# A change to a kernel

A Trainium2 kernel in raw Bass. Each change is traced through the code before it is run; then its result is given, and at the end why.

## The inputs

The reference program's inputs, by name, type and shape:

~~~text
x: float32 [6250, 128]
src: int32 [206250]
dst: int32 [206250]
edge_type_9: int32 [206250]
L0_gnn_W: float32 [128, 128]
L0_gnn_b: float32 [128]
L1_gnn_W_msg: float32 [128, 128]
L1_gnn_b_msg: float32 [128]
L1_gnn_edge_embed: float32 [9, 128]
L1_gnn_W_ih: float32 [384, 128]
L1_gnn_W_hh: float32 [384, 128]
L1_gnn_b_ih: float32 [384]
L1_gnn_b_hh: float32 [384]
~~~

## The kernel

This version passes the check below. Parts that the changes do not touch are left out, as marked.

~~~python
import numpy as np
from contextlib import ExitStack, contextmanager
import concourse.bass as bass
from concourse import mybir
F32, F16, I32, I16 = mybir.dt.float32, mybir.dt.float16, mybir.dt.int32, mybir.dt.int16
ALU = mybir.AluOpType
ACT = mybir.ActivationFunctionType
AX = mybir.AxisListType.X
N, D, E, TYPES = 6250, 128, 206250, 9
LO = 125
BLOCKS = N // LO
EPS = 1e-5
CH = 250
CHUNKS = N // CH
CB = CH // LO
WIN = 2
CHWIN = CH // WIN
WINDOWS = N // WIN
EDGES_MAX = 128
TA, TB = 3, 3
SLOTS = BLOCKS + TB
WCOLS = WIN * SLOTS
BATCH = 25
BATCHES = CHWIN // BATCH
BANKW = 4
UNIT = 2 * BANKW
# ... lines 27 to 32 stand in the diff
STEPS = CHUNKS // SB
# ... lines 34 to 45 stand in the diff
sum_in0 sum_in1 gadded0 gadded1 gindex0 gindex1 grows0 grows1 gsums0 gsums1 gdiag0 gdiag1 gacross0 gacross1
# ... lines 47 to 52 left out
        self.eng, self.sem, self.base, self.k = eng, sem, 0, 0
    def did(self, ins):
        ins.then_inc(self.sem, 1)
        self.k += 1
        return ins
    def wait(self, but=0):
        self.eng.wait_ge(self.sem, self.base + self.k - but)
    @contextmanager
    def loop(self, i, times, steps):
        before = self.base + self.k
        self.base, self.k = before + steps * i, 0
        yield
        assert self.k == steps, (self.k, steps)
        self.base, self.k = before + steps * times, 0
def over_chunks(eng, body, chain=None, steps=0, first=1, last=0):
# ... lines 68 to 81 left out
def over_tiles(eng, body, chain=None, steps=0):
    body(0)
    with eng.Fori(0, PARTE - 1) as i:
# ... lines 85 to 87 left out
        else:
            body(i + 1)
# ... lines 90 to 96 stand in the diff
        return sems[name]
    def sb(name, shape, dt):
        return ctx.enter_context(nc.sbuf_tensor(name, shape, dt))
    def dram(name, shape, dt):
        return nc.dram_tensor(name, shape, dt).ap()
    with ctx:
        adj_d = dram("adjacency", (CHUNKS, 128, SLOTS * CH), F16)
        table_d = dram("rows", (N, D), F32)
        sum_d = [dram(f"row_sums{L}", (N + LO, D), F32) for L in range(2)]
# ... lines 106 to 116 left out
        HOT = 128 + WCOLS
        work = sb("work", [128, BATCH * HOT], F32)
# ... lines 119 to 121 left out
        typehot = hot[:, :, :, LO - BLOCKS:HOT].rearrange("p s k (m h) -> p s k m h", h=SLOTS)[:, :, :, :, BLOCKS:SLOTS]
# ... lines 123 to 135 stand in the diff
        ident = sb("ident", [128, 128], F32)
        identh = sb("identh", [128, 128], F16)
        zeroh = sb("zeroh", [128, 512], F16)
        ghot = sb("ghot", [128, 192], F16)
        ones = sb("ones", [128, 128], F32)
        thr = sb("thr", [128, CHUNKS], F32)
        thr16 = work[:, 0:(WINDOWS + 1) // 2].bitcast(I16)[:, 0:WINDOWS]
        heads_i = sb("heads_i", [LO, HPART], I32)
# ... lines 144 to 146 left out
        row = sb("row", [128, CHUNKS], F32)
# ... lines 148 to 156 stand in the diff
        flag_i = sb("flag_i", [1, 1], I32)
# ... lines 158 to 174 left out
        gsc = sb("gsc", [128, D], F32)
        ginv = sb("ginv", [128, 1], F32)
# ... lines 177 to 185 left out
        second = ring32[:, SLOTS * CH // 2:SLOTS * CH]
        cand = second[:, 0:CHUNKS * HLEN].rearrange("p (g n) -> p g n", g=CHUNKS)
# ... lines 188 to 194 stand in the diff
            if len(shape) > 1:
                a = a.rearrange("p (a b) -> p a b", a=shape[0])
            return a, at + n
        emb_sb, at = carve(work, (WINDOWS + 1) // 2, TYPES, D)
        sq, at = carve(work, at, D)
        gtmp, at = carve(work, at, D)
        late = work
        x1s, at = carve(late, 2048, CB, D)
        h1s, at = carve(late, at, CB, D)
        tbs, at = carve(late, at, CB, D)
        rz, at = carve(late, at, 2, CH)
        aggr, at = carve(late, at, CH)
        hst, at = carve(late, at, CH)
        msgs, at = carve(late, at, CH)
        nin, at = carve(late, at, CH)
        nn, at = carve(late, at, CH)
        hnew, at = carve(late, at, CH)
        ps = ctx.enter_context(nc.psum_tensor("ps", [128, 8, 512], F32))
        psD = [ps[:, k, 0:CH] for k in range(2)]
        psX = ps[0:LO, 2, 0:CB * D].rearrange("p (b f) -> p b f", f=D)
        psT = ps[:, 3, 0:CH]
        psM = ps[0:LO, 4, 0:CB * D].rearrange("p (b f) -> p b f", f=D)
        psRZ = ps[:, 2, :].rearrange("p (a n) -> p a n", a=2)[:, :, 0:CH]
# ... lines 218 to 233 stand in the diff
        cut = lambda k, n: gbuf[:, 128 * k:128 * k + n]
        rows_in, erows_in, diag, same, lower, sums, before = (cut(k, 128) for k in range(7))
# ... lines 236 to 239 left out
        sum_in = cut(9, 256).rearrange("p (b f) -> p b f", f=D)
# ... lines 241 to 253 stand in the diff
            sp.dma_start(raw_dst[LO - 1:LO, 0:PARTE], dst.rearrange("(p n) -> p n", p=LO)[LO - 1:LO, :])\
# ... lines 255 to 273 left out
            act.wait_ge(sem("sq_sum"), 1)
# ... lines 275 to 285 left out
        def prepare_tensor(pe):
            pe.wait_ge(sem("consts"), 1)
            for m in range(STEPS):
                pe.wait_ge(sem("compared"), m + 1)
                for g in range(SB):
                    for j in range(HPART):
                        last = pe.matmul(psCnt[m][:, g:g + 1],
# ... lines 293 to 306 stand in the diff
            gp.memset(ident[:, :], 0.0).then_inc(sem("g0"), 1)
            gp.memset(zeroh[:, :], 0.0)
# ... lines 309 to 315 stand in the diff
            gp.iota(iota_t[:, 1:1 + WIN, :], [[TB, WIN], [1, TB]], base=0, channel_multiplier=0,
                    allow_small_or_imprecise_dtypes=True)
            gp.wait_ge(sem("g0"), 2)
            gp.tensor_copy(identh[:, :], ident[:, :]).then_inc(sem("consts"), 1)
            def elements(a):
                return a.rearrange("(a n) -> a n", a=1)
            def candidates(m):
                gp.wait_ge(sem(f"rows_i{m}"), 1)
                for g in range(SB * m, SB * (m + 1)):
# ... lines 325 to 343 stand in the diff
            ch.did(v.tensor_scalar(row[P, at], psCnt[m], -1.0, 0.0, ALU.add, ALU.max))
            ch.wait()
            ch.did(v.tensor_scalar(row[P, at], row[P, at], float(HLEN), None, ALU.mult))
            ch.wait()
            v.tensor_copy(row_i[P, at], row[P, at]).then_inc(sem(f"rows_i{m}"), 1)
        def search_runs(v, ch, m):
            P, at = slice(0, LO), slice(SB * m, SB * (m + 1))
            v.wait_ge(sem(f"cand_in{m}"), 16 * SB)
            ch.did(v.tensor_tensor(below[P, :, :], cand[P, at, :], spread(thr[P, at], [LO, SB, HLEN]), ALU.is_lt))
            ch.wait()
            ch.did(v.tensor_reduce(cnt[P, at], below[P, :, :], AX, ALU.add))
            ch.wait()
            ch.did(v.tensor_tensor(run0[P, at], row[P, at], cnt[P, at], ALU.add))
            ch.wait()
# ... lines 358 to 419 stand in the diff
            v.wait_ge(sem("heads_in"), 16)
            ch.did(v.tensor_copy(heads[:, :], heads_i[:, :]))
            v.wait_ge(sem("thresholds"), 1)
            ch.wait()
            def compare(m):
                if m >= 2:
                    v.wait_ge(sem("counted"), m - 1)
                for j in range(HPART):
                    last = v.tensor_scalar(compared[P, m % 2, j, :], thr16[P, SW * m:SW * (m + 1)],
                                           heads[P, j:j + 1], None, ALU.is_gt)
                last.then_inc(sem("compared"), 1)
            compare(0)
            compare(1)
# ... lines 433 to 448 stand in the diff
            v.wait_ge(sem("sq_sum"), 1)
# ... lines 450 to 469 left out
            v.tensor_tensor(embh[:, 1, :], embs[:, :], embh[:, 0, :], ALU.subtract).then_inc(sem("scaled"), 1)
            v.wait_ge(sem("g_col"), 1)
# ... lines 472 to 478 left out
        def check_sorted(v, ch):
            P = slice(0, LO)
            v.wait_ge(sem("dst_in"), 32)
            ch.did(v.tensor_tensor(unsorted[P, :], raw_dst[P, 1:PARTE + 1], raw_dst[P, 0:PARTE], ALU.is_lt))
            ch.wait()
# ... lines 484 to 500 stand in the diff
            with v.Fori(0, n) as i:
                with ch.loop(i, n, 2 * (1 + WIN) * BATCHES):
                    build_vector(v, 2 * i + PEEL, 1, ch)
# ... lines 504 to 510 stand in the diff
            build_vector(v, CHUNKS - 1, 0, ch)
# ... lines 512 to 518 stand in the diff
        def blocks(n):
# ... lines 520 to 522 left out
        def post0_tensor(pe, n, t):
            if t == 0:
                positive(pe, sem("x1"), n)
                pe.wait_ge(sem("aggr"), n + 1)
                for j in range(CB):
                    last = pe.matmul(psX[:, j, :], aggr[:, LO * j:LO * (j + 1)], w0_sb[:, :], start=True, stop=True)
                last.then_inc(sem("psX"), 1)
            if t == 1:
                positive(pe, sem("hst"), n)
                pe.wait_ge(sem("h1"), n + 1)
                for j in range(CB):
                    last = pe.transpose(psT[:, LO * j:LO * (j + 1)], h1s[0:LO, j, :], ident[0:LO, 0:LO])
                last.then_inc(sem("psT"), 1)
            if t == 2:
                positive(pe, sem("tbs"), n)
                pe.wait_ge(sem("hst"), n + 1)
# ... lines 539 to 549 stand in the diff
            positive(act, sem("psT"), n)
            for j in range(CB):
                last = act.activation(h1s[P, j, :], x1s[P, j, :], ACT.Relu, bias=pnm[P, j:j + 1],
                                      scale=prs[P, j:j + 1])
            last.then_inc(sem("h1"), 1)
            act.wait_ge(sem("psT"), n + 1)
            positive(act, sem("psM"), n)
            positive(act, sem("h1T"), n)
            act.activation(hst[:, :], psT, ACT.Copy).then_inc(sem("hst"), 1)
            if split:
                act.wait_ge(sem("tbs"), n + 1)
                act.activation(tabv[1][P, blocks(q), 0, :], tbs[P, :, :], ACT.Copy).then_inc(sem("tab_hi"), 1)
        def post0_gpsimd(gp, n, q, split):
            gp.wait_ge(sem("x1"), n + 1)
            gp.tensor_copy(x_sb[0:LO, blocks(q), :], x1s[0:LO, :, :]).then_inc(sem("x1_kept"), 1)
            gp.wait_ge(sem("hst"), n + 1)
# ... lines 566 to 572 left out
            v.wait_ge(sem("psX"), n + 1)
            positive(v, sem("h1"), n)
            positive(v, sem("x1_kept"), n)
            v.tensor_tensor(x1s[P, :, :], psX, x_sb[P, blocks(q), :], ALU.add).then_inc(sem("x1"), 1)
            v.wait_ge(sem("x1"), n + 1)
# ... lines 578 to 587 left out
             .then_inc(sem("pvar"), 1)
            v.wait_ge(sem("pstd"), n + 1)
# ... lines 590 to 592 left out
            v.wait_ge(sem("psM"), n + 1)
            spent(n)
            v.tensor_tensor(tbs[P, :, :], psM, bm_sb[P, :].unsqueeze(1).broadcast_to([LO, CB, D]), ALU.add)\
             .then_inc(sem("tbs"), 1)
        def post1_tensor(pe, n, q, t):
            if t == 0:
                pe.wait_ge(sem("msg"), n + 1)
# ... lines 600 to 609 left out
            if t == 1:
                pe.wait_ge(sem("hnew"), n + 1)
                positive(pe, sem("result"), n)
# ... lines 613 to 622 stand in the diff
                last = act.activation(rz[:, a, :], psRZ[:, a, :], ACT.Sigmoid, bias=bg[:, a:a + 1])
            last.then_inc(sem("rz"), 1)
            act.wait_ge(sem("nin"), n + 1)
            act.activation(nn[:, :], nin[:, :], ACT.Tanh, bias=bg_i[:, 2:3]).then_inc(sem("nn"), 1)
# ... lines 627 to 641 left out
        def store_result(sp, n, q):
            sp.wait_ge(sem("result"), n + 1)
            sp.dma_start(out_v[:, blocks(q), :], x_sb[0:LO, blocks(q), :]).then_inc(sem("out"), 16)
# ... lines 645 to 654 left out
        def norm_scalar(act):
# ... lines 656 to 666 stand in the diff
            act.wait_ge(sem("turned"), g + 1)
# ... lines 668 to 676 stand in the diff
                if (own[0] + 1) * 10 <= units * UNIT * WIN:
# ... lines 678 to 743 left out
        def build_vector(v, c, par, ch):
            for b in range(BATCHES):
                slot = (par + b) % 2
                if b == 0:
                    v.wait_ge(sem("mch"), c + 1)
# ... lines 749 to 760 left out
                for d in range(WIN):
                    cols = slice(SLOTS * d, SLOTS * d + BLOCKS)
                    ch.did(v.tensor_tensor(
# ... lines 764 to 766 left out
                        col2.unsqueeze(2).broadcast_to([128, BATCH, BLOCKS // 2, 2]), ALU.is_equal))
# ... lines 768 to 775 stand in the diff
            sp.wait_ge(sem("evac"), UNITS * (c + 1))
            at = slice(c, c + 1) if isinstance(c, int) else bass.ds(c, 1)
            sp.dma_start(adj_d[at, :, :].rearrange("a p n -> (a p) n"), ring[:, par, :]).then_inc(sem(f"adj_out{par}"), 16)
        def chunk(L, c):
            if isinstance(c, int):
                if c < 2:
                    return (CHUNKS - 1 - c, CHUNKS - 3 - c)[L]
                if L and c >= CHUNKS - 2:
                    return c
            return c - 2
        def load_sync(sp, L, c, par):
            q = chunk(L, c)
            at = slice(q, q + 1) if isinstance(q, int) else bass.ds(q, 1)
            for j, (a, b) in enumerate(PARTS):
                if L == 0 and not (isinstance(c, int) and c >= CHUNKS - 2):
                    b = min(b, BLOCKS)
                sp.wait_ge(sem(f"used{L}"), 4 * (c - 2) + j + 1)
                sp.dma_start(ring[:, par, a * CH:b * CH],
                             adj_d[at, :, a * CH:b * CH].rearrange("a p n -> (a p) n"))\
                  .then_inc(sem(f"load{L}_{par}_{j}"), 16)
# ... lines 796 to 814 left out
        fast_summed = [lambda eng, n: eng.wait_ge(sem("used0"), 4 * n + 4),
                       lambda eng, n: eng.wait_ge(sem("used1"), 4 * n + 4)]
        def build_all_tensor(pe):
            pe.matmul(psDeg, zeroh[:, 0:128], zeroh[:, 0:BLOCKS * 10], start=True, stop=False, skip_group_check=True)
            own = []
            def body(c, par):
                if isinstance(c, int) and c == CHUNKS - 1:
                    pe.wait_ge(sem("flags"), 1)
# ... lines 823 to 829 stand in the diff
# ... lines 830 to 841 left out
            def body0(c, par):
                def between(j):
                    if not (isinstance(c, int) and c == 0) and j != 1:
                        post0_tensor(pe, c - 1, (0, None, 1, 2)[j])
                product_tensor(pe, 0, c, par, between, ready0)
            def body1(c, par):
                def between(j):
                    if isinstance(c, int) and c == 0:
                        if j < 3:
                            post0_tensor(pe, CHUNKS - 1, j)
                    elif j in (1, 3):
                        post1_tensor(pe, c - 1, chunk(1, c - 1) if isinstance(c, int) else c - 3, j // 2)
                product_tensor(pe, 1, c, par, between, ready1)
# ... lines 855 to 858 left out
        def fast_scalar(act):
            norm_scalar(act)
            act.wait_ge(sem("norm"), 1)
            for b in range(BLOCKS):
                act.activation(tabv[0][0:LO, b, 0, :], h0[0:LO, b, :], ACT.Copy, scale=norm[0:LO, b:b + 1])\
# ... lines 864 to 879 stand in the diff
                gp.tensor_tensor(a, a, b0_sb[0:LO, :].unsqueeze(1).broadcast_to([LO, CB, D]), ALU.add)\
                  .then_inc(sem("x_b"), 1)
            over_chunks(gp, add_bias)
        def fast_gpsimd(gp):
            gp.wait_ge(sem("turned"), CHUNKS)
# ... lines 885 to 898 left out
            v.wait_ge(sem("x_b"), CHUNKS)
# ... lines 900 to 902 left out
        def fast_sync(sp):
            sp.wait_ge(sem("tab1_zero"), 1)
            sp.wait_ge(sem("scaled"), 1)
            for k in range(TA):
                sp.dma_start(tabv[1][LO + k:LO + k + 1, BLOCKS:SLOTS, :, :],
                             embh[TB * k:TB * (k + 1), :, :]).then_inc(sem("emb_in"), 16)
# ... lines 909 to 929 stand in the diff
                sp.dma_start(sum_d[k].rearrange("(p r) f -> p (r f)", p=LO), zero).then_inc(sem("sum_zero"), 16)
            sp.wait_ge(sem("scaled"), 1)
# ... lines 932 to 934 left out
            def sums_in(L, n):
                positive(sp, sem(f"gturned{L}"), n)
                sp.dma_start(sum_in[0:LO, :, :], sum_v[L][:, blocks(n), :]).then_inc(sem(f"sum_in{L}"), 16)
            def body0(n, par):
                sums_in(0, n)
# ... lines 940 to 957 stand in the diff
            gp.memset(tab[0].bitcast(I32), 0).then_inc(sem("tab_zero"), 1)
# ... lines 959 to 965 left out
            for L in range(2):
# ... lines 967 to 970 left out
                def tile(t):
                    gp.wait_ge(sem(f"gindex{L}"), t + 1)
                    gp.sem_inc(sem("g_seen"), 1)
# ... lines 974 to 979 left out
                    gp.sem_inc(sem("g_seen"), 1)
                    gp.indirect_dma_start(sum_d[L], bass.IndirectOffsetOnAxis(idst[0:NE, :], 0),
                                          sums[0:NE, :], None, compute_op=ALU.add).then_inc(sem(f"gadded{L}"), 16)
# ... lines 983 to 985 left out
# ... lines 986 to 1005 stand in the diff
# ... lines 1006 to 1010 left out
            v.wait_ge(sem("x_b"), CHUNKS)
# ... lines 1012 to 1047 left out
                pe.wait_ge(sem("ghot"), t + 1)
# ... lines 1049 to 1067 left out
                def body(n, par):
                    pe.wait_ge(sem(f"sum_in{L}"), 16 * n + 16)
                    for j in range(CB):
                        last = pe.transpose(psD[par][:, LO * j:LO * (j + 1)], sum_in[0:LO, j, :], ident[0:LO, 0:LO])
                    last.then_inc(sem(f"gturned{L}"), 1)
                    for k in range(steps):
                        post(pe, n, k) if L == 0 else post(pe, n, n, k)
# ... lines 1075 to 1077 left out
            eng.wait_ge(sem("flag_set"), 1)
# ... lines 1079 to 1082 left out
                general(eng)
# ... lines 1084 to 1090 stand in the diff
            prepare_scalar(act)
# ... lines 1092 to 1100 left out
            ch = Chain(v, sem("v_prep"))
# ... lines 1102 to 1109 left out
def kernel(x, src, dst, edge_type_9, L0_gnn_W, L0_gnn_b, L1_gnn_W_msg, L1_gnn_b_msg, L1_gnn_edge_embed,
           L1_gnn_W_ih, L1_gnn_W_hh, L1_gnn_b_ih, L1_gnn_b_hh):
    import concourse.bacc as bacc
    from concourse.bass_utils import run_bass_kernel_spmd
# ... lines 1114 to 1120 stand in the diff
    }
# ... lines 1122 to 1128 left out
~~~

## The check

Each version is built for the chip and then run in the instruction-level simulator with its race detector on. The run must end, and the outputs must be finite and agree with the reference within bounds. A version can fail by a data race, a semaphore race, a deadlock, NaN or inf, wrong values, a read of memory that it has not written, or a refusal by the build. The simulator fills memory that was never written with NaN and refuses most reads of bytes that still belong to an earlier tile.

## Change 1, to the kernel above

~~~diff
--- before.py
+++ after.py
@@ -27,6 +27,8 @@
 UNITS = (CHWIN + UNIT - 1) // UNIT
 PSLOTS = 3
 PARTE = E // LO
+FRING = 10
+BY_DVE = 4
 HEADS, HLEN = 1250, 165
 HPART = HEADS // LO
 SB = 5
@@ -34,12 +36,13 @@
 NOWHERE = 8191
 MAGIC = 12582912.0
 HSCALE = 4096.0
+EDGE = 3 * EDGES_MAX
 PARTS = [(0, 14), (14, 27), (27, 40), (40, SLOTS)]
 SEMAPHORES = """
 heads_in col_set dst_in x_in0 x_in1 x_in2 x_in3 x_in4 weights_in sq_sum eps_set
 wm_norm sums0 mean0 var0 std0 nmr0 h0_done turned consts thresholds compared counted squares scaled g_col
-flags flag_sum fields g0 rows_i0 rows_i1 rows_i2 rows_i3 rows_i4 cand_in0 cand_in1 cand_in2 cand_in3 cand_in4
-run_i runs_in0 runs_in1 runs_in2 runs_in3 g_unpack x_b v_prep flag_set x1 aggr psX hst h1 psT tbs psM pvar pstd
+flags flag_sum fields_v fields_p g0 rows_i0 rows_i1 rows_i2 rows_i3 rows_i4 cand_in0 cand_in1 cand_in2 cand_in3 cand_in4
+run_i runs_in0 runs_in1 runs_in2 runs_in3 runs_in4 g_unpack x_b v_prep flag_set x1 aggr psX hst h1 psT tbs psM pvar pstd
 pnm h1T tab_hi x1_kept tab_lo msg rz nin psRZ psN hnew result psO nn out deg deg_root onehot evac built degree
 adj_out0 adj_out1 mch used0 used1 spent degrees tab0 tab0_hi emb_in norm tab1_zero v_fast v_general g_seen
 flat_in tab_zero sum_zero gemb_out h0_scaled table_out table1_out g1 ghist ghot gerows gturned0 gturned1
@@ -90,7 +93,7 @@
 def positive(eng, sem, value):
     if not isinstance(value, int) or value > 0:
         eng.wait_ge(sem, value)
-def gnn(nc, x, src, dst, typ, w0t, b0, wmt, bm, emb, wiht, whht, bih, bhh, out):
+def gnn(nc, x, edges, dst, dst_heads, w0t, b0, wmt, bm, emb, wiht, whht, bih, bhh, out):
     ctx = ExitStack()
     sems = {name: ctx.enter_context(nc.semaphore(name)) for name in SEMAPHORES}
     def sem(name):
@@ -123,13 +126,15 @@
         ring32 = ring[:, :, :].rearrange("p a n -> p (a n)").bitcast(I32)
         RUNW = CHUNKS * 3 * EDGES_MAX
         tabs32 = tabs[:, :].bitcast(F32)
-        runs = tabs32[:, 0:RUNW].bitcast(I32).rearrange("p (g k e) -> p g k e", g=CHUNKS, k=3)
-        fields = tabs32[:, 0:RUNW].bitcast(F16).rearrange("p (g k e) -> p g k e", g=CHUNKS, k=6)
+        runs = tabs32[:, 0:RUNW].bitcast(I32).rearrange("p (g n) -> p g n", g=CHUNKS)
+        run_edge = runs.rearrange("p g (e k) -> p g k e", k=3)
+        fields = sb("fields", [128, FRING, 4, EDGES_MAX], F16)
         F_TA, F_SMALL, F_LO, F_COL = range(4)
-        UW = (SB - 2) * EDGES_MAX
-        unp = tabs32[:, RUNW:RUNW + 8 * UW].rearrange("p (k n) -> p k n", k=8)
+        UW = 2 * EDGES_MAX
+        temps_v = tabs32[:, RUNW:RUNW + 4 * UW].rearrange("p (k n) -> p k n", k=4)
+        temps_p = tabs32[:, RUNW + 4 * UW:RUNW + 12 * UW].rearrange("p (k n) -> p k n", k=8)
         mch = sb("mch", [128, 2, 2, CHWIN, 2], F16)
-        mch_s = sb("mch_s", [128, 2, 1 + WIN, CHWIN], F16)
+        mch_s = sb("mch_s", [128, 2, 1 + WIN, CHWIN, TB], F16)
         iota_w = sb("iota_w", [128, WCOLS], F16)
         iota_lo = sb("iota_lo", [128, 128], F16)
         iota_t = sb("iota_t", [128, 1 + WIN, TB], F16)
@@ -148,9 +153,6 @@
         row_i = sb("row_i", [128, CHUNKS], I32)
         run0 = sb("run0", [128, CHUNKS], F32)
         run_i = sb("run_i", [128, CHUNKS], I32)
-        two_runs = sb("two_runs", [128, 2, 3, EDGES_MAX], F32)
-        two_fields = sb("two_fields", [128, 2, 4, EDGES_MAX], F16)
-        two = sb("two", [128, 3, 2], F32)
         inside = sb("inside", [128, CHUNKS], F32)
         over = sb("over", [128, CHUNKS], F32)
         flags = sb("flags", [128, 4], F32)
@@ -188,7 +190,7 @@
         raw_dst = second[:, CHUNKS * HLEN:CHUNKS * HLEN + PARTE + 1]
         at = CHUNKS * HLEN + PARTE + 1
         below = second[:, at:at + (SB * HLEN + 1) // 2].bitcast(F16)[:, 0:SB * HLEN].rearrange("p (g n) -> p g n", g=SB)
-        unsorted = tabs32[:, RUNW:RUNW + PARTE]
+        unsorted = tabs32[:, RUNW + 12 * UW:RUNW + 12 * UW + PARTE // 2].bitcast(F16)
         def carve(words, at, *shape):
             n = int(np.prod(shape))
             a = words[:, at:at + n]
@@ -218,16 +220,17 @@
         psN = ps[:, 3, :].rearrange("p (a n) -> p a n", a=2)[:, :, 0:CH]
         psO = psM
         psDeg = ps[:, 6, 0:BLOCKS * 10]
-        psG = ps[:, 0, SB:SB + 1]
+        psG = ps[:, 7, 504:505]
         psCnt = [ps[0:LO, k, 0:SB] for k in range(STEPS)]
         psTurn = ps[:, 7, 0:4 * CHWIN].rearrange("p (k w) -> p k w", k=4)
         psFlag = ps[0:1, 7, 508:509]
-        x_v = x.rearrange("(b p) f -> p b f", p=LO)
-        out_v = out.rearrange("(b p) f -> p b f", p=LO)
-        table_v = table_d.rearrange("(b p) f -> p b f", p=LO)
+        x_v = x.rearrange("(p b) f -> p b f", p=LO)
+        out_v = out.rearrange("(p b) f -> p b f", p=LO)
+        table_v = table_d.rearrange("(p b) f -> p b f", p=LO)
         XP = 5
         XB = BLOCKS // XP
-        flat_i = ring32[:, 0:3 * PARTE].rearrange("p (a n) -> p a n", a=3)
+        flat_e = ring32[:, 0:3 * PARTE]
+        flat_i = flat_e.rearrange("p (n a) -> p a n", a=3)
         flat_f = ring32[:, 3 * PARTE:7 * PARTE].bitcast(F32).rearrange("p (a n) -> p a n", a=4)
         src_f, dst_f, q_f, lo_f = (flat_f[:, k, :] for k in range(4))
         gbuf = work[:, 0:2048]
@@ -241,13 +244,12 @@
         psB = ps[:, 5, 0:128]
         psS = ps[:, 7, 0:128]
         NE = LO
-        sum_v = [sum_d[L][0:N, :].rearrange("(b p) f -> p b f", p=LO) for L in range(2)]
+        sum_v = [sum_d[L][0:N, :].rearrange("(p b) f -> p b f", p=LO) for L in range(2)]
         def spread(a, shape):
             return a.unsqueeze(2).broadcast_to(shape)
-        RUNS_PART = ["0"] * 2 + ["1"] * (SB - 2) + ["2"] * SB + ["3"] * (CHUNKS - 2 * SB)
+        RUNS_PART = ["0"] * 2 + ["1"] * (SB - 2) + ["2"] * 1 + ["3"] * (SB - 1) + ["4"] * (CHUNKS - 2 * SB)
         def prepare_sync(sp):
-            sp.dma_start(heads_i[:, :], dst.rearrange("(p j n) -> p j n", j=HPART, n=HLEN)[:, :, 0:1]
-                         .rearrange("p j n -> p (j n)"), allow_slow_non_contiguous=True).then_inc(sem("heads_in"), 16)
+            sp.dma_start(heads_i[:, :], dst_heads).then_inc(sem("heads_in"), 16)
             sp.wait_ge(sem("col_set"), 1)
             halo = bass.AP(tensor=dst.tensor, offset=dst.offset, ap=[[PARTE, LO - 1], [1, PARTE + 1]])
             sp.dma_start(raw_dst[0:LO - 1, :], halo).then_inc(sem("dst_in"), 16)
@@ -293,14 +295,11 @@
                                          compared[0:LO, m % 2, j, CHWIN * g:CHWIN * (g + 1)], onesh[0:LO, :],
                                          start=j == 0, stop=j == HPART - 1)
                 last.then_inc(sem("counted"), 1)
-                if m == 2:
-                    pe.wait_ge(sem("squares"), 1)
-                    pe.matmul(psB, ones[:, :], sq[:, :], start=True, stop=True).then_inc(sem("sq_sum"), 1)
+            pe.wait_ge(sem("squares"), 1)
+            pe.matmul(psB, ones[:, :], sq[:, :], start=True, stop=True).then_inc(sem("sq_sum"), 1)
             turn_tensor(pe, 0)
-            pe.wait_ge(sem("scaled"), 1)
-            pe.matmul(psG, gsc[0:1, :], ones[0:1, 0:1], start=True, stop=True).then_inc(sem("g_col"), 1)
         def prepare_gpsimd(gp):
-            gp.iota(thr16, [[WIN, WINDOWS]], base=0, channel_multiplier=0).then_inc(sem("thresholds"), 1)
+            gp.iota(thr16, [[WIN, CHUNKS], [BLOCKS, CHWIN]], base=0, channel_multiplier=0).then_inc(sem("thresholds"), 1)
             gp.memset(onesh[:, :], 1.0)
             gp.memset(raw_dst[:, PARTE:PARTE + 1], NOWHERE).then_inc(sem("col_set"), 1)
             gp.memset(ones[:, :], 1.0)
@@ -309,7 +308,7 @@
             gp.wait_ge(sem("g0"), 1)
             gp.affine_select(out=ident[:, :], in_=ident[:, :], compare_op=ALU.not_equal, fill=1.0, base=0,
                              pattern=[[-1, 128]], channel_multiplier=1).then_inc(sem("g0"), 1)
-            gp.iota(thr[:, :], [[CH, CHUNKS]], base=0, channel_multiplier=WIN, allow_small_or_imprecise_dtypes=True)
+            gp.iota(thr[:, :], [[WIN, CHUNKS]], base=0, channel_multiplier=BLOCKS, allow_small_or_imprecise_dtypes=True)
             gp.iota(iota_w[:, :], [[1, WCOLS]], base=0, channel_multiplier=0, allow_small_or_imprecise_dtypes=True)
             gp.iota(iota_lo[:, :], [[1, 128]], base=0, channel_multiplier=0, allow_small_or_imprecise_dtypes=True)
             gp.iota(iota_t[:, 0, :], [[1, TA]], base=0, channel_multiplier=0, allow_small_or_imprecise_dtypes=True)
@@ -325,19 +324,22 @@
                     gp.indirect_dma_start(cand[0:LO, g, :], None, elements(dst),
                                           bass.IndirectOffsetOnAxis(row_i[0:LO, g:g + 1], 1))\
                       .then_inc(sem(f"cand_in{m}"), 16)
-            def run_edges(m):
-                gp.wait_ge(sem("run_i"), m + 1)
-                for g in range(SB * m, SB * (m + 1)):
-                    for k, a in enumerate((src, dst, typ)):
-                        gp.indirect_dma_start(runs[0:LO, g, k, :], None, elements(a),
-                                              bass.IndirectOffsetOnAxis(run_i[0:LO, g:g + 1], 1))\
-                          .then_inc(sem("runs_in" + RUNS_PART[g]), 16)
+            def run_edges(first, last):
+                gp.wait_ge(sem("run_i"), first // SB + 1)
+                for g in range(first, last):
+                    gp.indirect_dma_start(runs[0:LO, g, :], None, edges.rearrange("(a n) k -> a (n k)", a=1),
+                                          bass.IndirectOffsetOnAxis(run_i[0:LO, g:g + 1], 1))\
+                      .then_inc(sem("runs_in" + RUNS_PART[g]), 16)
             candidates(0)
-            run_edges(0)
-            for m in range(1, STEPS):
-                candidates(m)
-            for m in range(1, STEPS):
-                run_edges(m)
+            candidates(1)
+            run_edges(0, 2)
+            candidates(2)
+            run_edges(2, SB)
+            run_edges(SB, 2 * SB)
+            candidates(3)
+            candidates(4)
+            for m in range(2, STEPS):
+                run_edges(SB * m, SB * (m + 1))
         def search_scalars(v, ch, m):
             P, at = slice(0, LO), slice(SB * m, SB * (m + 1))
             v.wait_ge(sem("counted"), m + 1)
@@ -358,62 +360,71 @@
             ch.did(v.tensor_scalar(run0[P, at], run0[P, at], float(E - EDGES_MAX), None, ALU.min))
             ch.wait()
             ch.did(v.tensor_scalar(inside[P, at], run0[P, at], float(E - EDGES_MAX), None, ALU.is_lt))
-            v.tensor_copy(run_i[P, at], run0[P, at]).then_inc(sem("run_i"), 1)
-        def unpack(eng, ch, n, edges, first, fields_of, over_of, inside_of, wait):
-            P = slice(0, LO)
-            t0, t1, t2, t3, t4, u0, u1, u2 = (
-                unp[P, k, 0:n * EDGES_MAX].rearrange("p (g e) -> p g e", g=n) for k in range(8))
-            fused = eng is nc.vector
-            def step(*ops):
-                for (o, a, scalar, b, op0, op1), u in zip(ops, (u0, u1, u2)):
-                    if fused:
-                        ch.did(eng.scalar_tensor_tensor(o, a, scalar, b, op0, op1))
-                    else:
-                        ch.did(eng.tensor_scalar(u[:, :, 0:a.shape[-1]], a, scalar, None, op0))
-                wait()
-                if not fused:
-                    for (o, a, scalar, b, op0, op1), u in zip(ops, (u0, u1, u2)):
-                        ch.did(eng.tensor_tensor(o, u[:, :, 0:a.shape[-1]], b, op1))
-                    wait()
-            ch.did(eng.tensor_scalar(t0, edges[:, :, 0, :], 1.0 / LO, 0.5 / LO - 0.5, ALU.mult, ALU.add))
+            v.tensor_scalar(run_i[P, at], run0[P, at], 3.0, None, ALU.mult).then_inc(sem("run_i"), 1)
+        def unpack_vector(v, ch, g, n):
+            P, at, to = slice(0, LO), slice(g, g + n), slice(g % FRING, g % FRING + n)
+            t_q, t_d, t_t, t_a = (temps_v[P, k, 0:n * EDGES_MAX].rearrange("p (g e) -> p g e", g=n)
+                                  for k in range(4))
+            e_src, e_dst, e_typ = (run_edge[P, at, k, :] for k in range(3))
+            f_lo, f_col, f_ta, f_small = (fields[P, to, k, :] for k in (F_LO, F_COL, F_TA, F_SMALL))
+            ch.did(v.tensor_scalar(t_q, e_src, 1.0 / BLOCKS, 0.5 / BLOCKS - 0.5, ALU.mult, ALU.add))
+            ch.did(v.tensor_tensor(t_d, e_dst, spread(thr[P, at], [LO, n, EDGES_MAX]), ALU.subtract))
+            ch.did(v.tensor_scalar(t_t, e_typ, 0.0, float(TYPES - 1), ALU.max, ALU.min))
+            ch.wait()
+            ch.did(v.tensor_scalar(f_lo, t_q, MAGIC, MAGIC, ALU.add, ALU.subtract))
+            ch.did(v.tensor_scalar(t_d, t_d, -1.0, float(WIN), ALU.max, ALU.min))
+            ch.did(v.tensor_scalar(t_a, t_t, float(TB), None, ALU.is_ge))
+            ch.wait()
+            ch.did(v.scalar_tensor_tensor(t_q, f_lo, -float(BLOCKS), e_src, ALU.mult, ALU.add))
+            ch.did(v.scalar_tensor_tensor(f_ta, t_t, float(2 * TB), t_a, ALU.is_ge, ALU.add))
+            ch.did(v.scalar_tensor_tensor(over[P, at].unsqueeze(2), t_d[:, :, EDGES_MAX - 1:EDGES_MAX], float(WIN),
+                                          inside[P, at].unsqueeze(2), ALU.is_lt, ALU.mult))
+            ch.wait()
+            ch.did(v.scalar_tensor_tensor(f_col, t_d, float(SLOTS), t_q, ALU.mult, ALU.add))
+            ch.did(v.scalar_tensor_tensor(t_t, f_ta, -float(TB), t_t, ALU.mult, ALU.add))
+            ch.wait()
+            ch.did(v.scalar_tensor_tensor(f_small, t_d, float(TB), t_t, ALU.mult, ALU.add))
+            ch.wait()
+            v.sem_inc(sem("fields_v"), n)
+        def unpack_gpsimd(gp, ch, g, n):
+            P, at, to = slice(0, LO), slice(g, g + n), slice(g % FRING, g % FRING + n)
+            t_q, t_h, t_d, t_t, t_a, t_u, t_w, t_o = (temps_p[P, k, 0:n * EDGES_MAX].rearrange("p (g e) -> p g e", g=n)
+                                                      for k in range(8))
+            e_src, e_dst, e_typ = (run_edge[P, at, k, :] for k in range(3))
+            f_lo, f_col, f_ta, f_small = (fields[P, to, k, :] for k in (F_LO, F_COL, F_TA, F_SMALL))
+            o_u, o_w = over[P, at].unsqueeze(2), t_o[:, :, 0:1]
+            ch.wait()
+            ch.did(gp.tensor_scalar(t_q, e_src, 1.0 / BLOCKS, 0.5 / BLOCKS - 0.5, ALU.mult, ALU.add))
+            ch.did(gp.tensor_copy(t_w, e_src))
             for k in range(n):
-                ch.did(eng.tensor_scalar(t2[:, k, :], edges[:, k, 1, :], first[:, k:k + 1], -1.0,
-                                         ALU.subtract, ALU.max))
-            ch.did(eng.tensor_scalar(t3, edges[:, :, 2, :], 0.0, float(TYPES - 1), ALU.max, ALU.min))
-            wait()
-            ch.did(eng.tensor_scalar(t0, t0, MAGIC, MAGIC, ALU.add, ALU.subtract))
-            ch.did(eng.tensor_scalar(t2, t2, float(WIN), None, ALU.min))
-            ch.did(eng.tensor_scalar(t4, t3, float(TB), None, ALU.is_ge))
-            wait()
-            step((t1, t0, -float(LO), edges[:, :, 0, :], ALU.mult, ALU.add),
-                 (fields_of(F_COL), t2, float(SLOTS), t0, ALU.mult, ALU.add),
-                 (t4, t3, float(2 * TB), t4, ALU.is_ge, ALU.add))
-            ch.did(eng.tensor_copy(fields_of(F_LO), t1))
-            ch.did(eng.tensor_copy(fields_of(F_TA), t4))
-            step((t3, t4, -float(TB), t3, ALU.mult, ALU.add),
-                 (over_of, t2[:, :, EDGES_MAX - 1:EDGES_MAX], float(WIN), inside_of, ALU.is_lt, ALU.mult))
-            step((fields_of(F_SMALL), t2, float(TB), t3, ALU.mult, ALU.add))
-        def unpack_vector(v, ch, g, n):
-            P, at = slice(0, LO), slice(g, g + n)
-            unpack(v, ch, n, runs[P, at, :, :], thr[P, at], lambda k: fields[P, at, k, :],
-                   over[P, at].unsqueeze(2), inside[P, at].unsqueeze(2), ch.wait)
-            v.sem_inc(sem("fields"), n)
-        UNPACK_STEPS = 3 + 4 + 3 + 6 + 2 + 4 + 2 + 2
-        def unpack_gpsimd(gp, ch, g):
-            P, at = slice(0, LO), bass.ds(g, 2)
-            def wait():
-                ch.wait()
-                gp.sem_inc(sem("g_seen"), 1)
-            ch.did(gp.tensor_copy(two_runs[P, :, :, :], runs[P, at, :, :]))
-            ch.did(gp.tensor_copy(two[P, 0, :], thr[P, at]))
-            ch.did(gp.tensor_copy(two[P, 1, :], inside[P, at]))
-            wait()
-            unpack(gp, ch, 2, two_runs[P, :, :, :], two[P, 0, :], lambda k: two_fields[P, :, k, :],
-                   two[P, 2, :].unsqueeze(2), two[P, 1, :].unsqueeze(2), wait)
-            ch.did(gp.tensor_copy(over[P, at], two[P, 2, :]))
-            ch.did(gp.tensor_copy(fields[P, at, 0:4, :], two_fields[P, :, :, :]))
-            wait()
-            gp.sem_inc(sem("fields"), 2)
+                ch.did(gp.tensor_scalar(t_d[:, k, :], e_dst[:, k, :], thr[P, g + k:g + k + 1], -1.0,
+                                        ALU.subtract, ALU.max))
+            ch.did(gp.tensor_scalar(t_t, e_typ, 0.0, float(TYPES - 1), ALU.max, ALU.min))
+            ch.wait()
+            positive(gp, sem("turned"), g + n - FRING)
+            ch.did(gp.tensor_scalar(t_q, t_q, MAGIC, MAGIC, ALU.add, ALU.subtract))
+            ch.did(gp.tensor_scalar(t_d, t_d, float(WIN), None, ALU.min))
+            ch.did(gp.tensor_scalar(t_a, t_t, float(TB), None, ALU.is_ge))
+            ch.did(gp.tensor_scalar(t_u, t_t, float(2 * TB), None, ALU.is_ge))
+            ch.wait()
+            ch.did(gp.tensor_copy(f_lo, t_q))
+            ch.did(gp.tensor_scalar(t_h, t_q, -float(BLOCKS), None, ALU.mult))
+            ch.did(gp.tensor_tensor(t_a, t_a, t_u, ALU.add))
+            ch.did(gp.tensor_scalar(o_w, t_d[:, :, EDGES_MAX - 1:EDGES_MAX], float(WIN), None, ALU.is_lt))
+            ch.wait()
+            ch.did(gp.tensor_tensor(t_h, t_h, t_w, ALU.add))
+            ch.did(gp.tensor_scalar(t_q, t_d, float(SLOTS), None, ALU.mult))
+            ch.did(gp.tensor_copy(f_ta, t_a))
+            ch.did(gp.tensor_scalar(t_u, t_a, -float(TB), None, ALU.mult))
+            ch.did(gp.tensor_scalar(t_d, t_d, float(TB), None, ALU.mult))
+            ch.did(gp.tensor_tensor(o_u, o_w, inside[P, at].unsqueeze(2), ALU.mult))
+            ch.wait()
+            ch.did(gp.tensor_tensor(f_col, t_q, t_h, ALU.add))
+            ch.did(gp.tensor_tensor(t_t, t_t, t_u, ALU.add))
+            ch.wait()
+            ch.did(gp.tensor_tensor(f_small, t_d, t_t, ALU.add))
+            ch.wait()
+            gp.sem_inc(sem("fields_p"), n)
         def prepare_vector(v, ch):
             P = slice(0, LO)
             v.memset(epst[:, :], EPS).then_inc(sem("eps_set"), 1)
@@ -433,16 +444,16 @@
             search_scalars(v, ch, 0)
             compare(2)
             search_scalars(v, ch, 1)
+            compare(3)
+            search_scalars(v, ch, 2)
             v.wait_ge(sem("consts"), 1)
             search_runs(v, ch, 0)
+            compare(4)
             v.wait_ge(sem("weights_in"), 160)
             v.tensor_tensor(sq[:, :], wm_sb[:, :], wm_sb[:, :], ALU.mult).then_inc(sem("squares"), 1)
-            compare(3)
-            search_scalars(v, ch, 2)
-            compare(4)
-            check_sorted(v, ch)
             search_scalars(v, ch, 3)
-            v.wait_ge(sem("runs_in0"), 16 * 3 * 2)
+            search_runs(v, ch, 1)
+            v.wait_ge(sem("runs_in0"), 16 * 2)
             unpack_vector(v, ch, 0, 2)
             search_scalars(v, ch, 4)
         def scale_vector(v, ch):
@@ -484,17 +495,17 @@
             ch.did(v.tensor_reduce(flags[P, 1:2], unsorted[P, :], AX, ALU.max))
             ch.wait()
         def build_all_vector(v, ch):
+            build_vector(v, 0, 0, ch)
             scale_vector(v, ch)
-            build_vector(v, 0, 0, ch)
             norm0_vector(v, ch)
-            v.wait_ge(sem("runs_in1"), 16 * 3 * (SB - 2))
-            unpack_vector(v, ch, 2, SB - 2)
-            for m in range(1, STEPS):
+            v.wait_ge(sem("runs_in1"), 16 * (SB - 2))
+            unpack_vector(v, ch, 2, 2)
+            build_vector(v, 1, 1, ch)
+            check_sorted(v, ch)
+            search_runs(v, ch, 2)
+            build_vector(v, 2, 0, ch)
+            for m in range(3, STEPS):
                 search_runs(v, ch, m)
-            build_vector(v, 1, 1, ch)
-            build_vector(v, 2, 0, ch)
-            v.wait_ge(sem("runs_in2"), 16 * 3 * SB)
-            unpack_vector(v, ch, SB, 2)
             build_vector(v, 3, 1, ch)
             build_vector(v, 4, 0, ch)
             n = (CHUNKS - PEEL - 2) // 2
@@ -504,7 +515,7 @@
                     build_vector(v, 2 * i + PEEL + 1, 0, ch)
             build_vector(v, CHUNKS - 2, 1, ch)
             P = slice(0, LO)
-            v.wait_ge(sem("fields"), CHUNKS)
+            v.wait_ge(sem("fields_p"), CHUNKS - BY_DVE)
             ch.did(v.tensor_reduce(flags[P, 0:1], over[P, :], AX, ALU.max))
             ch.wait()
             v.tensor_tensor(flags[P, 2:3], flags[P, 0:1], flags[P, 1:2], ALU.add).then_inc(sem("flags"), 1)
@@ -512,7 +523,7 @@
             v.wait_ge(sem("flag_sum"), 1)
             v.tensor_scalar(flag_i[:, :], psFlag, 0.0, None, ALU.is_gt).then_inc(sem("flag_set"), 1)
         def block_of(v, ch, q, s):
-            ch.did(v.tensor_scalar(q, s, 1.0 / LO, 0.5 / LO - 0.5, ALU.mult, ALU.add))
+            ch.did(v.tensor_scalar(q, s, 1.0 / BLOCKS, 0.5 / BLOCKS - 0.5, ALU.mult, ALU.add))
             ch.wait()
             ch.did(v.tensor_scalar(q, q, MAGIC, MAGIC, ALU.add, ALU.subtract))
             ch.wait()
@@ -539,11 +550,16 @@
                 for j in range(CB):
                     last = pe.matmul(psM[:, j, :], hst[:, LO * j:LO * (j + 1)], wm_sb[:, :], start=True, stop=True)
                 last.then_inc(sem("psM"), 1)
+        def by_block(a):
+            return a.rearrange("p (d w) -> p d w", d=CB)
+        def from_nodes(a, paired):
+            return a.rearrange("p (w d) -> p d w", d=CB) if paired else by_block(a)
         def post0_scalar(act, n, q, par, summed, split):
+            fast = split
             P = slice(0, LO)
             summed(act, n)
             positive(act, sem("psX"), n)
-            act.activation(aggr[:, :], psD[par], ACT.Relu, scale=1.0 / HSCALE).then_inc(sem("aggr"), 1)
+            act.activation(by_block(aggr), from_nodes(psD[par], fast), ACT.Relu, scale=1.0 / HSCALE).then_inc(sem("aggr"), 1)
             act.wait_ge(sem("pvar"), n + 1)
             act.activation(prs[P, :], pmv[P, :, 1], ACT.Sqrt, bias=epst[P, :]).then_inc(sem("pstd"), 1)
             act.wait_ge(sem("pnm"), n + 1)
@@ -613,10 +629,10 @@
                 for j in range(CB):
                     last = pe.transpose(psO[:, j, :], hnew[:, LO * j:LO * (j + 1)], ident[:, :])
                 last.then_inc(sem("psO"), 1)
-        def post1_scalar(act, n, par, summed):
+        def post1_scalar(act, n, par, summed, fast):
             summed(act, n)
             positive(act, sem("psN"), n)
-            act.activation(msgs[:, :], psD[par], ACT.Copy, scale=ginv[:, 0:1]).then_inc(sem("msg"), 1)
+            act.activation(by_block(msgs), from_nodes(psD[par], fast), ACT.Copy, scale=ginv[:, 0:1]).then_inc(sem("msg"), 1)
             act.wait_ge(sem("psRZ"), n + 1)
             positive(act, sem("hnew"), n)
             for a in range(2):
@@ -656,11 +672,13 @@
             act.wait_ge(sem("deg"), 1)
             act.activation(norm[0:LO, :], deg[0:LO, :], ACT.Sqrt).then_inc(sem("deg_root"), 1)
         def turn_tensor(pe, g):
-            pe.wait_ge(sem("fields"), g + 1)
+            if isinstance(g, int) and g < BY_DVE:
+                pe.wait_ge(sem("fields_v"), g + 1)
+            else:
+                pe.wait_ge(sem("fields_p"), g + 1 - BY_DVE)
             positive(pe, sem("mch"), g)
             for k, f in enumerate((F_LO, F_COL, F_TA, F_SMALL)):
-                lhs = fields[0:LO, g:g + 1, f, :] if isinstance(g, int) else fields[0:LO, bass.ds(g, 1), f, :]
-                last = pe.matmul(psTurn[:, k, :], lhs.rearrange("p g e -> p (g e)"), identh[0:LO, 0:LO],
+                last = pe.matmul(psTurn[:, k, :], fields[0:LO, g % FRING, f, :], identh[0:LO, 0:LO],
                                  start=True, stop=True)
             last.then_inc(sem("turned"), 1)
         def turn_scalar(act, g, par):
@@ -668,9 +686,10 @@
             positive(act, sem("onehot"), BATCHES * (g - 1))
             for k in range(2):
                 act.activation(mch[:, par, k, :, :], spread(psTurn[:, k, :], [128, CHWIN, 2]), ACT.Copy)
-            act.activation(mch_s[:, par, 0, :], psTurn[:, 2, :], ACT.Copy)
-            act.activation(mch_s[:, par, 1:1 + WIN, :], psTurn[:, 3, :].unsqueeze(1).broadcast_to([128, WIN, CHWIN]),
-                           ACT.Copy).then_inc(sem("mch"), 1)
+            act.activation(mch_s[:, par, 0, :, :], spread(psTurn[:, 2, :], [128, CHWIN, TB]), ACT.Copy)
+            for d in range(WIN):
+                last = act.activation(mch_s[:, par, 1 + d, :, :], spread(psTurn[:, 3, :], [128, CHWIN, TB]), ACT.Copy)
+            last.then_inc(sem("mch"), 1)
         def build_tensor(pe, c, par):
             own = [0]
             def own_degrees(units):
@@ -768,8 +787,7 @@
                 ch.wait(but=WIN)
                 v.tensor_tensor(typehot[:, slot, :, :, :],
                                 iota_t[:, :, :].unsqueeze(1).broadcast_to([128, BATCH, 1 + WIN, TB]),
-                                mch_s[:, par, :, at].rearrange("p m k -> p k m").unsqueeze(3)
-                                    .broadcast_to([128, BATCH, 1 + WIN, TB]),
+                                mch_s[:, par, :, at, :].rearrange("p m k t -> p k m t"),
                                 ALU.is_equal).then_inc(sem("onehot"), 1)
         PEEL = 5
         def build_sync(sp, c, par):
@@ -823,7 +841,11 @@
                     pe.matmul(psFlag, flags[0:LO, 2:3], ones[0:LO, 0:1], start=True, stop=True)\
                       .then_inc(sem("flag_sum"), 1)
                 own.append(build_tensor(pe, c, par))
-            over_chunks(pe, body, first=PEEL, last=2)
+                if isinstance(c, int) and c == 0:
+                    pe.wait_ge(sem("scaled"), 1)
+                    pe.matmul(psG, gsc[0:1, :], ones[0:1, 0:1], start=True, stop=True).then_inc(sem("g_col"), 1)
+            for c in range(CHUNKS):
+                body(c, c % 2)
             pe.wait_ge(sem("evac"), UNITS * CHUNKS)
             for j in range(own[-1], CH // 10):
                 degree_tensor(pe, 0, j)
@@ -864,16 +886,18 @@
                    .then_inc(sem("tab0_hi"), 1)
             act.wait_ge(sem("tab1_zero"), 1)
             over_chunks(act, lambda c, par: post0_scalar(act, c, chunk(0, c), par, fast_summed[0], True), first=3)
-            over_chunks(act, lambda c, par: post1_scalar(act, c, 1 - par, fast_summed[1]))
+            over_chunks(act, lambda c, par: post1_scalar(act, c, 1 - par, fast_summed[1], True))
         def build_all_gpsimd(gp):
-            gp.wait_ge(sem("fields"), SB + 2)
-            gp.wait_ge(sem("runs_in2"), 16 * 3 * SB)
-            gp.wait_ge(sem("runs_in3"), 16 * 3 * (CHUNKS - 2 * SB))
             ch = Chain(gp, sem("g_unpack"))
-            n = (CHUNKS - SB - 2) // 2
-            with gp.Fori(0, n) as i:
-                with ch.loop(i, n, UNPACK_STEPS):
-                    unpack_gpsimd(gp, ch, 2 * i + SB + 2)
+            gp.wait_ge(sem("runs_in1"), 16 * (SB - 2))
+            gp.wait_ge(sem("runs_in2"), 16)
+            unpack_gpsimd(gp, ch, 4, 2)
+            gp.wait_ge(sem("runs_in3"), 16 * (SB - 1))
+            unpack_gpsimd(gp, ch, 6, 2)
+            unpack_gpsimd(gp, ch, 8, 2)
+            gp.wait_ge(sem("runs_in4"), 16 * (CHUNKS - 2 * SB))
+            for g in range(10, CHUNKS, 2):
+                unpack_gpsimd(gp, ch, g, min(2, CHUNKS - g))
             def add_bias(c, par):
                 gp.wait_ge(sem("h0_done"), c + 1)
                 a = x_sb[0:LO, blocks(c), :]
@@ -909,21 +933,17 @@
             sp.wait_ge(sem("adj_out0"), 16 * ((CHUNKS + 1) // 2))
             sp.wait_ge(sem("adj_out1"), 16 * (CHUNKS // 2))
             for L in range(2):
-                load_sync(sp, L, 2, 0)
-                with sp.Fori(0, (CHUNKS - 5) // 2) as i:
-                    load_sync(sp, L, 2 * i + 3, 1)
-                    load_sync(sp, L, 2 * i + 4, 0)
-                load_sync(sp, L, CHUNKS - 2, 1)
-                load_sync(sp, L, CHUNKS - 1, 0)
-            over_chunks(sp, lambda c, par: store_result(sp, c, chunk(1, c)), first=3, last=2)
+                for c in range(2, CHUNKS):
+                    load_sync(sp, L, c, c % 2)
+            for c in range(CHUNKS):
+                store_result(sp, c, chunk(1, c))
             sp.wait_ge(sem("emb_in"), 16 * TA)
             sp.wait_ge(sem("out"), 16 * CHUNKS)
         def general_sync(sp):
             sp.wait_ge(sem("adj_out0"), 16 * ((CHUNKS + 1) // 2))
             sp.wait_ge(sem("adj_out1"), 16 * (CHUNKS // 2))
             sp.wait_ge(sem("degrees"), 1)
-            for k, a in enumerate((src, dst, typ)):
-                sp.dma_start(flat_i[0:LO, k, :], a.rearrange("(p n) -> p n", p=LO)).then_inc(sem("flat_in"), 16)
+            sp.dma_start(flat_e[0:LO, :], edges.rearrange("(p n) k -> p (n k)", p=LO)).then_inc(sem("flat_in"), 16)
             sp.wait_ge(sem("tab_zero"), 1)
             zero = tab[0].bitcast(F32)[0:LO, :][:, 0:(N + LO) // LO * D]
             for k in range(2):
@@ -940,18 +960,20 @@
                 sp.wait_ge(sem("tbs"), n + 1)
                 sp.dma_start(table_v[:, blocks(n), :], tbs[0:LO, :, :]).then_inc(sem("table1_out"), 16)
             sp.wait_ge(sem("gadded0"), 16 * PARTE)
-            over_chunks(sp, body0)
+            for n in range(CHUNKS):
+                body0(n, n % 2)
             sp.wait_ge(sem("gadded1"), 16 * PARTE)
             def body1(n, par):
                 sums_in(1, n)
                 store_result(sp, n, n)
-            over_chunks(sp, body1)
+            for n in range(CHUNKS):
+                body1(n, n % 2)
             sp.wait_ge(sem("out"), 16 * CHUNKS)
         def general_scalar(act):
             norm_scalar(act)
             done = lambda L: lambda eng, n: eng.wait_ge(sem(f"gturned{L}"), n + 1)
             over_chunks(act, lambda n, par: post0_scalar(act, n, n, par, done(0), False))
-            over_chunks(act, lambda n, par: post1_scalar(act, n, par, done(1)))
+            over_chunks(act, lambda n, par: post1_scalar(act, n, par, done(1), False))
         def general_gpsimd(gp):
             gp.wait_ge(sem("degrees"), 1)
             gp.memset(before[:, :], 1.0).then_inc(sem("g1"), 1)
@@ -986,20 +1008,20 @@
         def general_vector(v):
             ch = Chain(v, sem("v_general"))
             P = slice(0, LO)
-            v.wait_ge(sem("flat_in"), 48)
+            v.wait_ge(sem("flat_in"), 16)
             v.wait_ge(sem("g1"), 2)
             ch.did(v.tensor_copy(src_f[P, :], flat_i[P, 0, :]))
             ch.did(v.tensor_copy(dst_f[P, :], flat_i[P, 1, :]))
             ch.did(v.tensor_scalar(flat_i[P, 2, :], flat_i[P, 2, :], 0.0, float(TYPES - 1), ALU.max, ALU.min))
             ch.wait()
             block_of(v, ch, q_f[P, :], src_f[P, :])
-            ch.did(v.scalar_tensor_tensor(lo_f[P, :], q_f[P, :], -float(LO), src_f[P, :], ALU.mult, ALU.add))
+            ch.did(v.scalar_tensor_tensor(lo_f[P, :], q_f[P, :], -float(BLOCKS), src_f[P, :], ALU.mult, ALU.add))
             ch.wait()
             with v.Fori(0, PARTE) as t:
                 at = bass.ds(t, 1)
                 v.wait_ge(sem("ghist"), t + 1)
-                v.tensor_scalar(ghot[P, 0:LO], iota_lo[P, 0:LO], lo_f[P, at], None, ALU.is_equal)
-                v.tensor_scalar(ghot[P, 128:128 + BLOCKS], iota_lo[P, 0:BLOCKS], q_f[P, at], None, ALU.is_equal)\
+                v.tensor_scalar(ghot[P, 0:LO], iota_lo[P, 0:LO], q_f[P, at], None, ALU.is_equal)
+                v.tensor_scalar(ghot[P, 128:128 + BLOCKS], iota_lo[P, 0:BLOCKS], lo_f[P, at], None, ALU.is_equal)\
                  .then_inc(sem("ghot"), 1)
             def reduced():
                 v.wait_ge(sem("ghist"), PARTE + 2)
@@ -1084,7 +1106,8 @@
         @block.sync
         def _(sp):
             prepare_sync(sp)
-            over_chunks(sp, lambda c, par: build_sync(sp, c, par), first=PEEL)
+            for c in range(CHUNKS):
+                build_sync(sp, c, c % 2)
             branch(sp, fast_sync, general_sync)
         @block.scalar
         def _(act):
@@ -1114,7 +1137,8 @@
     turned = lambda a: np.ascontiguousarray(np.asarray(a).T)
     by_gate = lambda a: np.ascontiguousarray(np.asarray(a).reshape(3, D).T)
     arrays = {
-        "x": np.asarray(x), "src": np.asarray(src), "dst": np.asarray(dst), "typ": np.asarray(edge_type_9),
+        "x": np.asarray(x), "edges": np.stack([np.asarray(a) for a in (src, dst, edge_type_9)], axis=1),
+        "dst": np.asarray(dst), "dst_heads": np.ascontiguousarray(np.asarray(dst)[::HLEN].reshape(LO, HPART)),
         "w0t": turned(L0_gnn_W), "b0": np.asarray(L0_gnn_b), "wmt": turned(L1_gnn_W_msg),
         "bm": np.asarray(L1_gnn_b_msg), "emb": np.asarray(L1_gnn_edge_embed), "wiht": turned(L1_gnn_W_ih),
         "whht": turned(L1_gnn_W_hh), "bih": by_gate(L1_gnn_b_ih), "bhh": by_gate(L1_gnn_b_hh),
~~~

### Trace

1. The hunks, in diff order.
 - Constants: FRING=10, BY_DVE=4, EDGE. `fields` splits into `fields_v` and `fields_p`, and `runs_in4` is added.
 - `gnn` takes `edges` (N×3) and `dst_heads`.
 - `runs` is interleaved, `fields` becomes a 10-slot SBUF ring, temporaries are split per engine, and `mch_s` gains a TB axis. The `two*` tensors go.
 - `unsorted` is halved to F16. `psG` moves from bank 0 to bank 7 column 504. Nodes regroup as `(p b)`.
 - The PE does `sq_sum` after all counts, and the `psG` matmul after `build_tensor(0)`.
 - Thresholds step by BLOCKS per partition. The order of gathers and searches changes, and there are two new unpackers.
 - `build_vector(v, 0, 0, ch)` now precedes `scale_vector`.
 - Block/low roles swap, the `from_nodes` permutation is added, `turn_tensor` waits change, and several loops are unrolled.

2. Constants: N=6250, LO=125, BLOCKS=50, CH=250, CHUNKS=25, WIN=2, CHWIN=125, SLOTS=53, WCOLS=106, SB=5, STEPS=5. RUNW = 25*3*128 = 9600 and UW=256. The runs fill words 0 to 9599 and the vector temporaries 9600 to 10623. GpSimd's run to 12671, then `unsorted` follows. The regions are disjoint. `unsorted` has PARTE//2 = 825 words, which is 1650 F16 elements and equals PARTE.

3. Does the ring overwrite a slot still needed? g=10, n=2 writes slots 0 and 1 after `positive(gp, sem("turned"), g + n - FRING)`, which is turned ≥ 2. At g=22 it waits for 14 and writes slots 2 and 3, last used by chunks 12 and 13. At g=24, n=1 it waits for 15 and writes slot 4, last used by chunk 14. `turned` is on the last of four matmuls, and the Trainium skill page on TensorE states that matmuls complete in program order. The ring is ordered.

4. Are the field counts reachable? Vector gives 2+2=4 on `fields_v`. GpSimd gives three pairs, then seven pairs at g=10 to 22, then one: 6+14+1=21. The wait for CHUNKS-BY_DVE is 21. Chunk 4 waits for `fields_p` ≥ 1, reached by the first pair.

5. Gather waits: runs_in0 has 2 gathers (32), runs_in1 3 (48), runs_in2 1 (16), runs_in3 4 (64), runs_in4 15 (240). Each matches its wait. `run_edges(2, SB)` waits for run_i 1, `run_edges(SB, 2 * SB)` for run_i 2 from `search_runs(v, ch, 1)` in the prologue, and m=2 for run_i 3 after chunk 1. `candidates(3)` needs `rows_i3`, produced before the vector's wait on runs_in0. No cycle appears here.

6. Unpack hazards on GpSimd: `t_q` is rewritten as `t_d*SLOTS` in the group where `t_h` has already been taken from it and waited for, and `t_h` adds `t_w`. `f_lo` copies `t_q` one waited group earlier. `t_d` is scaled in place beside `t_q = t_d*SLOTS`. Both work on the same partitions, and the skill page warns only about crossing cores; that does not show that the race detector accepts the unwaited overwrite of `t_d`. The result is d*53+block, as intended. The int32 run offset is run0*3, at most 618366, exact in fp32.

7. The permutation: pair window w with member d means node 2w+d inside a chunk with partition w. `from_nodes` maps `(w d)` to `d w`, and `(p b)` stores node p*50+b. The threshold 50p+2g agrees.

8. The moved `build_vector(v, 0, 0, ch)`: which bytes does it write? `work = sb("work", [128, BATCH * HOT], F32)` has HOT=128+106=234, so 5850 words. The one-hot view has two slots (`slot = (par + b) % 2`) of 25 rows by 234 halfwords, or 2*25*234=11700 halfwords = 5850 words. The printed `typehot` slicing has that slot/batch/HOT shape. The one-hots therefore occupy essentially all of `work`, slot 0 at words 0 to 2924 and slot 1 from 2925.

9. Who else lives there? `carve(work, (WINDOWS + 1) // 2, TYPES, D)` starts at 1563: `emb_sb` is 1563 to 2714, `sq` 2715 to 2842, `gtmp` 2843 to 2970. `sq` is read by PE before `turn_tensor(pe, 0)`, hence before mch 1 and the first one-hot, so that read closes. `emb_sb` is loaded in the prologue, while the scaled embeddings are made in `scale_vector`, ending in `embh[:, 1, :], embs[:, :], embh[:, 0, :]`. The lines forming `embs` are left out. Before the change `scale_vector` ran ahead of the first one-hot. Now 25 batches overwrite the embedding words first. No hunk moves the carve.

10. Is that only a value fault? After the last batch, b=24 in slot 0, vector increments `onehot` and proceeds into `scale_vector` with `v.wait_ge(sem("sq_sum"), 1)`, long satisfied. PE may still be reading both slots for its last batches. No printed wait orders those reads before a vector scratch write to `gtmp`, whose words straddle slots 0 and 1. The write itself is in the omitted lines, but this scratch has its natural place there.

11. PSUM likewise. UNIT=8 windows in banks of 4 gives two banks per unit, and PSLOTS=3 suggests banks 0 to 5, since 6 is `psDeg` and 7 is `psTurn`. `psB = ps[:, 5, 0:128]` holds the sum of squares. Vector waits on `sq_sum` at the head of `scale_vector`; the read of `psB` is in left-out lines. PE is by then free to write bank 5, because the one-hots of chunk 0 have been released. Nothing printed orders the read of `psB` before PE's writes.

12. `psG` in bank 7: `psTurn` is 0 to 499 and `psFlag` 508, so no bytes overlap. After `build_tensor(0)` PE writes column 504, and vector reads it after `g_col`; ACT's reads of `psTurn` of chunk 1 are in the same bank. The skill page on PSUM says two engines in one bank and quadrant collide even at different columns. Waits inside the omitted build code could close this.

13. Weighing: ring, counts, gathers and layout hold. The moved `scale_vector` breaks the sharing of `work` against live one-hots; banks 5 and 7 stay open. Destroyed embeddings would give finite wrong values only at the end, whereas unordered accesses during chunk 0 would be met earlier. The forecast is a data race, with wrong values as the runner-up. The reservation is that the operands of `scale_vector` are left out.

Verdict before the run: it fails with a data race (chance of passing: 13 in 100).

### Result

The version failed with a data race.

~~~text
RaceCondition: Single-core race (core 0)
READ(work) without proper synchronization with prior op WRITE(work) which is DVE instruction #110, but this READ is only synchronized with DVE instructions through #109.
Prior Instruction I-2731 : DVE TensorTensor out=[dt.float16@work_set+128:[[11700, 128], [234, 25], [1, 50]]] in=[dt.float16@iota_w_set:[[106, 128], [0, 25], [1, 50]], dt.float16@mch_set+450:[[1000, 128], [2, 25], [0, 25], [1, 2]]] op=AluOpType.is_equal  update:S[v_prep]++1
Current Instruction I-2736 : DVE TensorReduce wait:S[sq_sum]>=1 out=[dt.float32@work_set+2843:[[5850, 128], [1, 128]]] in=[dt.float32@work_set+1563:[[5850, 128], [1, 128], [128, 9]]] op=AluOpType.max axis=AxisListType.X apply_absolute_value=True  update:S[v_prep]++1
~~~

## Trying a fix

Steps 8 and 9 found it: I-2731 (DVE #110) one-hots `work`; I-2736 reads `emb_sb` from 1563, synced through #109. `scale_vector` must precede chunk 0 and `psG` must return with it. Same slip: chunk 1 fills ring half 1 before `check_sorted` and `search_runs` 2 to 4 read it.

~~~diff
--- before.py
+++ after.py
@@ -221,5 +221,5 @@
         psO = psM
         psDeg = ps[:, 6, 0:BLOCKS * 10]
-        psG = ps[:, 7, 504:505]
+        psG = ps[:, 0, SB:SB + 1]
         psCnt = [ps[0:LO, k, 0:SB] for k in range(STEPS)]
         psTurn = ps[:, 7, 0:4 * CHWIN].rearrange("p (k w) -> p k w", k=4)
@@ -299,4 +299,6 @@
             pe.matmul(psB, ones[:, :], sq[:, :], start=True, stop=True).then_inc(sem("sq_sum"), 1)
             turn_tensor(pe, 0)
+            pe.wait_ge(sem("scaled"), 1)
+            pe.matmul(psG, gsc[0:1, :], ones[0:1, 0:1], start=True, stop=True).then_inc(sem("g_col"), 1)
         def prepare_gpsimd(gp):
             gp.iota(thr16, [[WIN, CHUNKS], [BLOCKS, CHWIN]], base=0, channel_multiplier=0).then_inc(sem("thresholds"), 1)
@@ -496,15 +498,14 @@
             ch.wait()
         def build_all_vector(v, ch):
+            scale_vector(v, ch)
             build_vector(v, 0, 0, ch)
-            scale_vector(v, ch)
             norm0_vector(v, ch)
             v.wait_ge(sem("runs_in1"), 16 * (SB - 2))
             unpack_vector(v, ch, 2, 2)
+            check_sorted(v, ch)
+            for m in range(2, STEPS):
+                search_runs(v, ch, m)
             build_vector(v, 1, 1, ch)
-            check_sorted(v, ch)
-            search_runs(v, ch, 2)
             build_vector(v, 2, 0, ch)
-            for m in range(3, STEPS):
-                search_runs(v, ch, m)
             build_vector(v, 3, 1, ch)
             build_vector(v, 4, 0, ch)
@@ -842,7 +843,4 @@
                       .then_inc(sem("flag_sum"), 1)
                 own.append(build_tensor(pe, c, par))
-                if isinstance(c, int) and c == 0:
-                    pe.wait_ge(sem("scaled"), 1)
-                    pe.matmul(psG, gsc[0:1, :], ones[0:1, 0:1], start=True, stop=True).then_inc(sem("g_col"), 1)
             for c in range(CHUNKS):
                 body(c, c % 2)
~~~

Embedding reads now end before the first one-hot. Leaving `psG` after `build_tensor(0)` would deadlock on `g_col`, so its matmul returns to the prologue and its column to bank 0, away from live `psTurn`. Searches and the sort check finish before ring half 1 is reused; their gathers need only prologue results. The remaining risk is a hidden fault in the split unpackers or the field ring. The printed counts close, so a pass is likelier than not. Chance of passing: 72 in 100.

The patched version passed the check.

The pass shows that the new order of vector work runs without race or deadlock; the patched version was not run on a chip. It cures the reported fault and gives up three parts of the change: chunk 0's one-hots before `scale_vector`, the late `psG`, and the sort check and searches 2 to 4 after chunk 1's build. So the try's "must precede" is too strict: the early build could stay if `emb_sb`, `sq` and `gtmp` all lay outside `work`, should SBUF have room. Moving `emb_sb` alone would leave `gtmp` written over one-hots that PE may still read. The deadlock forecast rests on left-out waits in `build_tensor`, and no run tested the search hunk alone.

## Why change 1 failed

A same-engine read on VectorE needs a wait that covers the write before it, or an explicit drain: the Trainium skill's VectorE page says the per-op DRAIN does not make it safe. The last wait printed in a batch, `ch.wait(but=WIN)`, leaves two chained one-hot writes open. A wait alone would still read destroyed embeddings. `scale_vector` standing first protected them. Likewise `raw_dst` and `cand` must be read before chunk 1 fills their ring half.

The trace in hindsight. Steps 8 and 9 decided it: the moved build destroys `emb_sb`. The race itself was reached by a wrong pair.
 - Step 1, `edges` "(N×3)": `np.stack` of the three edge arrays gives E×3.
 - Step 9, "25 batches overwrite the embedding words": a chunk has 5 batches of 25 windows, and only slot 0 covers words 1563 to 2714, so three batches (b=0, 2, 4) do. Step 10's "b=24" is b=4 for the same reason.
 - Step 13, destroyed embeddings "would give finite wrong values only at the end": their read is itself the reported race, because the last two chained one-hot writes are unwaited.

Step 10's PE-against-`gtmp` pair is not the one reported and rests on left-out lines, though the message confirms `gtmp` is written there. Steps 11 and 12 also rest on left-out waits. The patched version returns `psG` to bank 0, so its pass does not test step 12. The trace missed the reads of ring half 1 after chunk 1's build, so step 13's "gathers and layout hold" is false for `cand` and `raw_dst`.

To carry over. When a phase is moved past another that reuses its buffer, list every tensor carved from that buffer and who reads it afterwards, and check same-engine reads against chained waits that leave the last writes out.
